# A change to a kernel

A Trainium2 kernel in raw Bass. Each change is traced through the code before it is run; then its result is given, and at the end why.

## The inputs

From the reference program:

~~~python
kernel_name = 'mk_cond_seq_d4_seqx_r8_0c1cfa'
~~~

The reference program's inputs, by name, type and shape:

~~~text
x: float32 [2, 512, 128]
cond_1024: float32 [2, 128]
fside_1x1xSxS_0: float32 [1, 1, 512, 512]
L0_cond_norm_g: float32 [128]
L0_cond_norm_b: float32 [128]
L0_cond_Wq: float32 [128, 128]
L0_cond_bq: float32 [128]
L0_cond_Wk: float32 [128, 128]
L0_cond_bk: float32 [128]
L0_cond_Wv: float32 [128, 128]
L0_cond_bv: float32 [128]
L0_cond_emb_W: float32 [128, 256]
L0_cond_emb_b: float32 [256]
L0_cond_sn_g: float32 [128]
L0_cond_sn_b: float32 [128]
L0_cond_out_W: float32 [128, 128]
L0_cond_out_b: float32 [128]
L1_cond_ada_w: float32 [128, 768]
L1_cond_ada_b: float32 [768]
L1_cond_ssm_w1: float32 [128, 128]
L1_cond_ssm_b1: float32 [128]
L1_cond_ssm_w2: float32 [128, 128]
L1_cond_ssm_b2: float32 [128]
L1_cond_ff_w1: float32 [128, 256]
L1_cond_ff_b1: float32 [256]
L1_cond_ff_w2: float32 [256, 128]
L1_cond_ff_b2: float32 [128]
L2_cond_norm1_g: float32 [128]
L2_cond_norm1_b: float32 [128]
L2_cond_Wq: float32 [128, 128]
L2_cond_Wk: float32 [128, 128]
L2_cond_Wv: float32 [128, 128]
L2_cond_Wo: float32 [128, 128]
L2_cond_norm2_g: float32 [128]
L2_cond_norm2_b: float32 [128]
L2_cond_W1: float32 [128, 512]
L2_cond_W2: float32 [512, 128]
L2_cond_ada_W: float32 [128, 768]
L2_cond_ada_b: float32 [768]
L3_cond_qkv_w: float32 [384, 128]
L3_cond_q_bias: float32 [128]
L3_cond_v_bias: float32 [128]
L3_cond_scale_mul: float32 [1, 16, 1, 1]
L3_cond_proj_w: float32 [128, 128]
L3_cond_proj_b: float32 [128]
L3_cond_fc1_w: float32 [512, 128]
L3_cond_fc1_b: float32 [512]
L3_cond_fc2_w: float32 [128, 512]
L3_cond_fc2_b: float32 [128]
L3_cond_ada_w: float32 [768, 128]
L3_cond_ada_b: float32 [768]
~~~

## The kernel

This version passes the check below. Parts that the changes do not touch are left out, as marked.

~~~python
from contextlib import ExitStack
import numpy as np
import concourse.bass as bass
from concourse import mybir
ALU = mybir.AluOpType
ACT = mybir.ActivationFunctionType
AX = mybir.AxisListType
F32 = mybir.dt.float32
F32R = mybir.dt.float32r
P = 128
B, T, H, DH = 2, 512, 16, 8
TT = T // P
HG = 4
NG = B * H // HG
NE = NG * HG * TT
GB = H // HG
SP = 32
ROLES = 4
SHIFT_ROLE = 3
RING = 3
LN_SCALE, ROOT_LN_SCALE = 2.0 ** 16, 2.0 ** 8
WARM = (8, 0, 4)
NPROB = 16
BOUND, BIAS_RANGE = 60.0, 80.0
BANKS = 3
LAG = 26
LN_EPS = [1e-5, 1e-5, 1e-6, 1e-6, 1e-5, 1e-5, 1e-6, 1e-6]
NLN = len(LN_EPS)
LN_STATE = [0, None, 1, 2, 3, 4, 5, 6]
SHIFTED = (0, 4, 6)
NMOD = 20
NUP = 7
NO_BIAS = (3, 4)
W_LOADS = [
    [("ones", 128), ("center", 128), ("cond", 2), ("scales", 16), ("vec", 100)],
    [("mod0", 256), ("ident", 128), ("blocks", 128), ("l0_q", 128),
     ("l0_k", 128), ("l0_v", 128), ("l0_bq", 128), ("l0_bv", 128), ("l0_o", 128)],
    [("mod", 18 * 128), ("l1_a", 128), ("l1_b", 128), ("l1_c", 256), ("l1_d", 256)],
    [("cos", 512), ("sin", 512), ("qcos", 512), ("qsin", 512), ("l2_q", 128), ("l2_qr", 128), ("l2_k", 128),
     ("l2_kr", 128), ("l2_v", 128), ("l2_o", 512), ("sumsel", HG), ("sumwide", 128), ("l2_a", 512), ("l2_b", 512)],
    [("l3_q", 128), ("l3_k", 128), ("l3_v", 128), ("l3_bv", 128), ("l3_o", 512), ("l3_a", 512), ("l3_b", 512)],
]
NHID = 11
VEC = {}
_at = 0
for _name, _n in [("modb", NMOD), ("g", 2 * NLN), ("b", 2 * NLN), ("outb", 2 * NUP), ("eps", NLN), ("bk", 1),
                  ("hidden", NHID), ("l3_bq", 1), ("scale", 1)]:
    VEC[_name] = _at
    _at += _n
NVEC = 100
MLPS = [
    (2, 1, "l1_a", "l1_b", 0, ACT.Gelu, 1),
    (3, 2, "l1_c", "l1_d", 1, ACT.Gelu_apprx_tanh, 2),
    (5, 4, "l2_a", "l2_b", 3, ACT.Gelu, 4),
    (7, 4, "l3_a", "l3_b", 7, ACT.Gelu_apprx_tanh, 6),
]
MLPS_BLOCKS = {m[2]: m[1] for m in MLPS}
def build(nc, xT, loads, bias_q, bias_k, rows_q, rows_k, out):
    ctx = ExitStack()
    with ctx:
        def sb(name, shape, dt=F32):
            return ctx.enter_context(nc.sbuf_tensor(name, shape, dt))
        def sem(name):
            return ctx.enter_context(nc.semaphore(name))
        wt, load_of = {}, {}
        tiles = []
        for n, cols in enumerate(W_LOADS):
            tile = sb(f"weights{n}", [P, sum(c for _, c in cols)])
            tiles.append(tile)
            at = 0
            for name, c in cols:
                wt[name] = tile[:, at:at + c]
                load_of[name] = n
                at += c
        vec = wt["vec"]
        ones, center_w, ident, blocks, sumsel = wt["ones"], wt["center"], wt["ident"], wt["blocks"], wt["sumsel"]
        state = [sb(f"state{k}", [P, B, T]) for k in range(2)]
        state_b = sb("state_b", [P, B, T])
        xc = sb("xc", [P, B, T])
        sq = sb("sq", [P, B, T])
        lnv = sb("lnv", [P, B, T])
        rstd = sb("rstd", [P, B, T])
        xn = sb("xn", [P, B, T])
        xm = sb("xm", [P, B, T])
        hid = sb("hid", [P, 4, B, T])
        silc = sb("silc", [P, 2])
        mods = sb("mods", [P, NMOD, B])
        scale1 = sb("scale1", [P, NLN - 1, B])
        ln_a = sb("ln_a", [P, NLN, B])
        ln_t = sb("ln_t", [P, NLN - 1, B])
        ln_b = sb("ln_b", [P, NLN, B])
        hid_b = sb("hid_b", [P, NHID, B])
        gate = sb("gate", [P, NUP, B])
        gate_b = sb("gate_b", [P, NUP, B])
        qs = sb("qs", [P, B, T])
        qd = hid[:, 0]
        qe = hid[:, 1]
        qp = hid[:, 2]
        qmx = sb("qmx", [P, B, TT * H])
        qsum = sb("qsum", [P, B, TT * H])
        kmx = sb("kmx", [P, B, 4])
        ke = hid[:, 3]
        ktok = lnv
        vtok = sq
        qT = rstd
        ysb = qs
        silh = xc
        qh = [hid[:, t].bitcast(F32R) for t in range(2)]
        ql = [hid[:, 2 + t].bitcast(F32R) for t in range(2)]
        vx = sb("vx", [P, NG, TT, HG, SP])
        qg = [sb(f"qg{u}", [P, T], F32R) for u in range(RING)]
        kg = [sb(f"kg{u}", [P, HG, T], F32R) for u in range(RING)]
        diag = sb("diag", [P, T])
        mx = [sb(f"mx{u}", [P, TT * HG]) for u in range(2)]
        nmx = [sb(f"nmx{u}", [P, TT, 2, HG], F32R) for u in range(2)]
        mrow = [sb(f"mrow{u}", [HG * 2, T], F32R) for u in range(2)]
        prob = [sb(f"prob{n}", [P, 2, T]) for n in range(NPROB // 2)]
        osb = [sb(f"osb{u}", [P, T]) for u in range(2)]
        inv = [sb(f"inv{u}", [P, TT * HG]) for u in range(2)]
        onorm = hid[:, :, :, :].rearrange("p a b t -> p (a b) t")
        junk = [sb(f"junk{n}", [P, T]) for n in range(2)]
        ctxm = junk[0][:, 0:B * P].rearrange("p (b n) -> p b n", b=B)
        bq_sb = wt["mod"][:, 0:TT * T].rearrange("p (q n) -> p q n", q=TT)
        bk_all = sb("bias_k", [P, TT, T])
        bk_sb = [bk_all[:, t, :] for t in range(TT)]
        qmul = sb("qmul", [P, 3])
        warm = sb("warm", [P, T], mybir.dt.bfloat16)
        flag = sb("flag", [1, 1], mybir.dt.int32)
        smax = sb("smax", [1, 3])
        bmax = sb("bmax", [P, TT])
        bmin = sb("bmin", [P, TT])
        brange = sb("brange", [P, TT])
        over = sb("over", [P, 1])
        over_all = sb("over_all", [P, 1])
        scratch = {(a, t): nc.dram_tensor(f"split_{t}{a}", [NG * HG * DH, ROLES, T], F32).ap()
                   for a in range(2) for t in "qk"}
        ps = ctx.enter_context(nc.psum_tensor("ps", [P, 8, T], F32))
        ld_x = [sem(f"ld_x{b}") for b in range(B)]
        ld_w = [sem(f"ld_w{n}") for n in range(len(W_LOADS))]
        ld_bq, ld_bk = sem("ld_bias_q"), sem("ld_bias_k")
        s_silc, s_modmm, s_mod, s_modok = sem("silu_cond"), sem("mod_products"), sem("mod_steps"), sem("mods_ready")
        s_x, s_xb = sem("x_ready"), sem("x_plus_bias")
        s_xc, s_sq, s_var, s_lnv, s_rstd, s_xnn, s_ln = (
            sem(n) for n in ("ln_centered", "ln_square", "ln_var", "ln_log", "ln_rstd", "ln_scaled", "ln_out"))
        s_hbmm, s_hb = sem("hidden_bias_products"), sem("hidden_bias")
        s_m1, s_hid, s_m2 = sem("mlp_first"), sem("mlp_hidden"), sem("mlp_second")
        s_q0, s_k0, s_v0 = sem("l0_q"), sem("l0_k"), sem("l0_v")
        s_qstep, s_qd, s_qe, s_qp = sem("l0_q_steps"), sem("l0_q_shifted"), sem("l0_q_exp"), sem("l0_q_probs")
        s_kstep, s_kb, s_ke = sem("l0_k_steps"), sem("l0_k_shift"), sem("l0_k_exp")
        s_vtok, s_ktT, s_ktok, s_ctx, s_ctxm, s_qTp, s_qT, s_y, s_ysb, s_silh, s_o0 = (
            sem(n) for n in ("l0_v_ready", "l0_k_turned", "l0_k_tokens", "l0_ctx", "l0_ctx_ready", "l0_q_turned",
                             "l0_q_features", "l0_y", "l0_y_ready", "l0_silu", "l0_out"))
        s_rows = sem("rows_written")
        s_warm = sem("warm_zeros")
        s_ones, s_qmul = sem("ones_rows"), sem("scale_clipped")
        att = []
        for a in range(3):
            att.append({n: sem(f"{n}{a}") for n in (
                "stage0", "stage1", "stage2", "b_raw", "b_exp", "pv", "o_copied", "o_spread",
                "o_norm") + (("bias_exp", "dv_biased", "gp_biased", "o_sum", "o_inv") if a == 2 else
                             ("mrow_in0", "mrow_in1", "a_score", "a_max", "nm_hi", "nm_lo", "m_turned", "m_row", "o_log", "o_rec"))})
            if a == 1:
                att[a]["b_score"] = sem("b_score1")
            if a < 2:
                att[a] |= {n: sem(f"{n}{a}") for n in (
                    "qkv", "rot", "qsum", "hi", "lo", "split_w0", "split_w1", "split_w2", "v_mm", "v_ready", "proj", "t1", "t2", "qf",
                    "nrm", "q_scale", "ln")}
        BOUNDED = 2
        s_flag0, s_over, s_flag, s_bmax, s_bshift, s_bdiag, s_bspread, s_bks = (
            sem(n) for n in ("flag_steps", "over_bounds_summed", "flag", "bias_max", "bias_shifted", "bias_diag",
                             "bias_shift_spread", "bias_k_shifted"))
        s_out = sem("out_written")
        def w(name, a=0, n=P):
            return wt[name][:, a:a + n]
        def prob_of(e):
            return prob[e % NPROB // 2][:, e % 2, :]
        def out_bank(v, i):
            return 6 + i % 2 if v == BOUNDED else 6
        def turn_bank(v, i):
            return 6 + i % 2 if v == BOUNDED else 7
        def v1(name, k=0):
            return vec[:, VEC[name] + k:VEC[name] + k + 1]
        def x_ready(eng, k, b):
            if k == 0:
                eng.wait_ge(ld_x[b], 16)
            else:
                eng.wait_ge(s_x, 2 * (k - 1) + b + 1)
        def loaded(eng, name):
            eng.wait_ge(ld_w[load_of[name]], 16)
        def nth(n, b):
            return 2 * n + b + 1
        def by_bound(eng, program):
            eng.wait_ge(s_flag, 1)
            unbounded = eng.value_load(flag[0:1, 0:1], min_val=0, max_val=1)
            with eng.If(unbounded == 0):
                program(BOUNDED)
            with eng.Else():
                program(1)
        mlp_base, at = [], 0
        for m in MLPS:
            mlp_base.append(at)
            at += 2 * m[1]
        up_of_mlp = {m[6]: n for n, m in enumerate(MLPS)}
        block = ctx.enter_context(nc.Block())
        @block.sync
        def _(sp):
            sp.dma_start(state[0][:, 0, :], xT[:, 0, :]).then_inc(ld_x[0], 16)
            sp.dma_start(tiles[0][:], loads[0]).then_inc(ld_w[0], 16)
            sp.dma_start(state[0][:, 1, :], xT[:, 1, :]).then_inc(ld_x[1], 16)
            for n in range(1, len(W_LOADS)):
                sp.dma_start(tiles[n][:], loads[n]).then_inc(ld_w[n], 16)
            sp.dma_start(bk_all[:], bias_k).then_inc(ld_bk, 16)
            sp.wait_ge(s_modmm, 1)
            sp.dma_start(bq_sb, bias_q).then_inc(ld_bq, 16)
            for a in range(2):
                for t, rows in (("q", rows_q), ("k", rows_k)):
                    sp.dma_start(scratch[a, t][:, SHIFT_ROLE, :], rows).then_inc(s_rows, 16)
            for a in range(2):
                s = att[a]
                def send(piece):
                    b, rows = ((0, slice(0, SP)), (0, slice(SP, P)), (1, slice(0, P)))[piece]
                    count = rows.stop - rows.start
                    done = att[a][f"split_w{piece}"]
                    for t in range(2):
                        dst = scratch[a, "qk"[t]][b * P + rows.start:b * P + rows.stop]
                        sp.wait_ge(att[a]["hi"], 2 * b + t + 1)
                        sp.dma_start((dst[:, 0:2, :], dst[:, 0:3:2, :])[t],
                                     qh[t][rows, b, :].bitcast(F32).unsqueeze(1).to_broadcast([count, 2, T])).then_inc(done, 16)
                        sp.wait_ge(att[a]["lo"], 2 * b + t + 1)
                        sp.dma_start(dst[:, 2 - t, :], ql[t][rows, b, :].bitcast(F32)).then_inc(done, 16)
                def groups(v):
                    s = att[v]
                    def stage(i):
                        if i >= RING:
                            sp.wait_ge(s["b_raw"], 16 * (i - RING + 1))
                        if i in (0, 1, GB):
                            sp.wait_ge(att[a][f"split_w{(0, 1, GB).index(i)}"], 16 * 4)
                        done = s[f"stage{i % RING}"]
                        sp.dma_start(qg[i % RING][:].bitcast(F32),
                                     scratch[a, "q"][i * SP:(i + 1) * SP].rearrange("d r n -> (d r) n")).then_inc(done, 16)
                        for j in range(HG):
                            rows = slice(SP * j, SP * (j + 1))
                            sp.dma_start(kg[i % RING][rows, j, :].bitcast(F32), scratch[a, "k"][(i * HG + j) * DH:(i * HG + j + 1) * DH].rearrange("d r n -> (d r) n")
                                         ).then_inc(done, 16)
                    def stage_m(i):
                        sp.wait_ge(s["m_row"], i + 1)
                        for t in range(2):
                            sp.dma_start(qg[i % RING][SHIFT_ROLE + ROLES * t::SP, :].bitcast(F32),
                                         mrow[i % 2][t * HG:(t + 1) * HG, :].bitcast(F32)).then_inc(s[f"mrow_in{i % 2}"], 16)
# ... lines 250 to 272 left out
        def _(pe):
            mm = nc.tensor.matmul
            def keep_warm(count, bank):
                for _ in range(count):
                    mm(ps[:, bank, :], warm[:, 0:P], warm[:], start=True, stop=True)
            def center(n, b):
                if LN_STATE[n] is None:
                    pe.wait_ge(s_ysb, b + 1)
                    src = ysb
                else:
                    x_ready(pe, LN_STATE[n], b)
                    src = state[LN_STATE[n] % 2]
                mm(ps[:, b, :], center_w, src[:, b, :], start=True, stop=True).then_inc(s_xc, 1)
            def variance(n, b):
                pe.wait_ge(s_sq, nth(n, b))
                mm(ps[:, 2 + b, :], ones, sq[:, b, :], start=True, stop=True).then_inc(s_var, 1)
            def norm(n):
                for b in range(B):
                    center(n, b)
                for b in range(B):
                    variance(n, b)
            def mlp_first(m, b, j):
                n, nb, w1 = MLPS[m][0:3]
                c = b * nb + j
                if j == 0:
                    pe.wait_ge(s_ln, nth(n, b))
                if c >= 4:
                    pe.wait_ge(s_hid, mlp_base[m] + c - 3)
                mm(ps[:, 4 + c % 4, :], w(w1, j * P), xm[:, b, :], start=True, stop=True).then_inc(s_m1, 1)
            def mlp_second(m):
                _, nb, _, w2, _, _, _ = MLPS[m]
                def term(b, j):
                    pe.wait_ge(s_hid, mlp_base[m] + b * nb + j + 1)
                    return mm(ps[:, b, :], w(w2, j * P), hid[:, j, b, :], start=(j == 0), stop=(j == nb - 1))
                return term
            def branch_and_norm(terms, term, done, n, following=None):
                for j in range(terms):
                    last = term(0, j)
                last.then_inc(done, 1)
                for j in range(terms):
                    if j == 1 and n is not None:
                        center(n, 0)
                    if j == 2 and n is not None:
                        variance(n, 0)
                    last = term(1, j)
                last.then_inc(done, 1)
                if n is None:
                    return
                if terms == 1:
                    center(n, 0)
                if terms == 2:
                    variance(n, 0)
                center(n, 1)
                if terms == 1:
                    variance(n, 0)
                if following is not None:
                    mlp_first(following, 0, 0)
                variance(n, 1)
            def mlp(m, n, begun=0, following=None):
                nb = MLPS[m][1]
                for c in range(begun, 2 * nb):
                    mlp_first(m, c // nb, c % nb)
                branch_and_norm(nb, mlp_second(m), s_m2, n, following)
            def attention(a):
                s = att[a]
                def softmax(v):
                    s = att[v]
                    ring = 2 * BANKS if v == BOUNDED else BANKS
                    def a_block(n):
                        i, qt, j = n // 16, n % 16 // 4, n % 4
                        if n % 16 == 0:
                            pe.wait_ge(s[f"stage{i % RING}"], (1 + HG) * 16 * (i // RING + 1))
                        if n >= BANKS:
                            pe.wait_ge(s["a_max"], n - BANKS + 1)
                        mm(ps[:, BANKS + n % BANKS, :], qg[i % RING][:, qt * P:(qt + 1) * P], kg[i % RING][:, j, :],
                           start=True, stop=True).then_inc(s["a_score"], 1)
                    def turn_max(i):
                        pe.wait_ge(s["nm_lo"], i + 1)
                        if i >= 1:
                            pe.wait_ge(s["m_row"], i)
                        if i >= 3:
                            pe.wait_ge(s["o_log"], i - 2)
                        for qt in range(TT):
                            last = nc.tensor.transpose(ps[0:2 * HG, 7, qt * P:(qt + 1) * P],
                                                       nmx[i % 2][:, qt, :, :].rearrange("p t j -> p (t j)").bitcast(F32),
                                                       ident)
                        last.then_inc(s["m_turned"], 1)
                    def score(e):
                        i, kt, j = e // 16, e % 16 // 4, e % 4
                        if e % 16 == 0:
                            if v == BOUNDED:
                                pe.wait_ge(s[f"stage{i % RING}"], (1 + HG) * 16 * (i // RING + 1))
                            else:
                                pe.wait_ge(s[f"mrow_in{i % 2}"], 32 * (i // 2 + 1))
                        if e >= ring:
                            pe.wait_ge(s["b_exp"], e - ring + 1)
                        mm(ps[:, e % ring, :], kg[i % RING][:, j, kt * P:(kt + 1) * P], qg[i % RING][:],
                           start=True, stop=True).then_inc(s["b_raw"], 1)
                    def values(n):
                        i, kt = n // TT, n % TT
                        if v == BOUNDED:
                            pe.wait_ge(s["dv_biased"], 3 * (n + 1))
                            pe.wait_ge(s["gp_biased"], n + 1)
                        else:
                            pe.wait_ge(s["b_exp"], 4 * n + 4)
                        if kt == 0:
                            pe.wait_ge(att[a]["v_ready"], TT * (1 + i // GB))
                            if v == BOUNDED and i >= 2:
                                pe.wait_ge(s["o_norm"], i - 1)
                            if v != BOUNDED and i >= 1:
                                pe.wait_ge(s["o_copied"], i)
                        for j in range(HG):
                            last = mm(ps[SP * j:SP * (j + 1), out_bank(v, i), :], vx[:, i, kt, j, :], prob_of(4 * n + j),
                                      start=(kt == 0), stop=(kt == TT - 1))
                        last.then_inc(s["pv"], 1)
                    def turn_sums(i):
                        pe.wait_ge(s["o_copied"], i + 1)
                        for qt in range(TT):
                            last = mm(ps[:, turn_bank(v, i), qt * HG:(qt + 1) * HG], osb[i % 2][:, qt * P:(qt + 1) * P], sumsel,
                                      start=True, stop=True)
                        last.then_inc(s["o_sum"], 1)
                    def spread_sums(i):
                        pe.wait_ge(s["o_copied"], i + 1)
                        if i >= 1:
                            pe.wait_ge(s["o_log"], i)
                        pe.wait_ge(s["m_row"], min(i + 3, NG))
                        mm(ps[:, 7, :], wt["sumwide"], osb[i % 2][:], start=True, stop=True).then_inc(s["o_spread"], 1)
                    def spread(i):
                        pe.wait_ge(s["o_inv"], i + 1)
                        for qt in range(TT):
                            for j in range(HG):
                                wide = inv[i % 2][:, qt * HG + j:qt * HG + j + 1].to_broadcast([P, SP])
                                last = mm(ps[SP * j:SP * (j + 1), turn_bank(v, i), qt * P:(qt + 1) * P], wide, ident, start=True, stop=True)
                        last.then_inc(s["o_spread"], 1)
                    pe.wait_ge(att[a]["rot"], (8, 2)[a])
                    pe.wait_ge(att[a]["qf"], 4)
                    pe.wait_ge(att[a]["v_ready"], B * TT)
                    if v != BOUNDED:
                        for n in range(LAG):
                            if n == 20:
                                turn_max(0)
                            a_block(n)
                    back = 13 if v == BOUNDED else ring + 3
                    for e in range(NE + back - 2):
                        i = e // 16
                        if e < NE:
                            score(e)
                        if v != BOUNDED and e + LAG < NE:
                            a_block(e + LAG)
                        if e >= back and (e - back) % 4 == 0:
                            values((e - back) // 4)
                        if v != BOUNDED and e % 16 == 9 and i + 1 < NG:
                            turn_max(i + 1)
                        if v == 0 and e == NE - 8:
                            pe.wait_ge(s_bdiag, TT)
                            mm(ps[:, BANKS, :], ones, diag[:], start=True, stop=True).then_inc(s_bspread, 1)
                            pe.wait_ge(s_flag0, 3)
                            mm(ps[:, BANKS + 1, 0:1], ones, over_all[:], start=True, stop=True).then_inc(s_over, 1)
                        if v != BOUNDED and e % 16 == 13 and 1 <= i < NG:
                            spread_sums(i - 1)
                        if v == BOUNDED and e % 16 == 3 and 2 <= i:
                            turn_sums(i - 2)
                        if v == BOUNDED and e % 16 == 7 and 2 <= i:
                            spread(i - 2)
                    keep_warm(WARM[2], 5)
                    if v == BOUNDED:
                        turn_sums(NG - 1)
                        spread(NG - 1)
                    else:
                        spread_sums(NG - 1)
                    def project(b, g):
                        pe.wait_ge(s["o_norm"], b * GB + g + 1)
                        return mm(ps[:, b, :], w(("l2_o", "l3_o")[a], g * P), onorm[:, b * GB + g, :],
                                  start=(g == 0), stop=(g == GB - 1))
                    branch_and_norm(GB, project, att[a]["proj"], (5, 7)[a], following=(2, 3)[a])
                if a == 0:
                    for b in range(B):
                        pe.wait_ge(s_ln, nth(4, b))
                        if b == 0:
                            loaded(pe, "l2_q")
                        for n, name in enumerate(("l2_q", "l2_qr", "l2_k", "l2_kr")):
                            if b:
                                pe.wait_ge(s["rot"], n + 1)
                            mm(ps[:, 4 + n, :], w(name), xm[:, b, :], start=True, stop=True).then_inc(s["qkv"], 1)
                        for t in range(TT):
                            last = mm(ps[:, b, t * P:(t + 1) * P], xm[:, b, t * P:(t + 1) * P], w("l2_v"),
                                      start=True, stop=True)
                        last.then_inc(s["v_mm"], 1)
                else:
                    for b in range(B):
                        pe.wait_ge(s_ln, nth(6, b))
                        for n, name in enumerate(("l3_q", "l3_k")):
                            mm(ps[:, 4 + 2 * b + n, :], w(name), xm[:, b, :], start=True, stop=True).then_inc(s["qkv"], 1)
                        for t in range(TT):
                            last = mm(ps[:, b, t * P:(t + 1) * P], xm[:, b, t * P:(t + 1) * P], w("l3_v"),
                                      start=True, stop=True)
                        last.then_inc(s["v_mm"], 1)
                        for n in range(2 * b, 2 * b + 2):
                            pe.wait_ge(s["t1"], n + 1)
                            if n >= 2:
                                pe.wait_ge(s["t2"], n - 1)
                            mm(ps[:, 2 + n % 2, :], blocks, (xc, sq)[n % 2][:, n // 2, :],
                               start=True, stop=True).then_inc(s["qsum"], 1)
                if a == 0:
                    softmax(0)
                else:
                    by_bound(pe, softmax)
            pe.wait_ge(s_warm, 1)
            keep_warm(WARM[0], 7)
            loaded(pe, "ones")
            pe.wait_ge(s_silc, 1)
            norm(0)
            loaded(pe, "l0_q")
            for b in range(B):
                pe.wait_ge(s_ln, nth(0, b))
                for t in range(TT):
                    last = mm(ps[:, 4 + b, t * P:(t + 1) * P], xm[:, b, t * P:(t + 1) * P], w("l0_q"), start=True, stop=True)
                last.then_inc(s_q0, 1)
                for t in range(TT):
                    last = mm(ps[:, b, t * P:(t + 1) * P], xm[:, b, t * P:(t + 1) * P], w("l0_v"), start=True, stop=True)
                last.then_inc(s_v0, 1)
                mm(ps[:, 2 + b, :], w("l0_k"), xm[:, b, :], start=True, stop=True).then_inc(s_k0, 1)
            for j in range(NMOD):
                if j == 2:
                    loaded(pe, "mod")
                wj = w("mod0", j * P) if j < 2 else w("mod", (j - 2) * P)
                last = mm(ps[:, 7, 2 * j:2 * j + 2], wj, silc[:], start=True, stop=True)
            last.then_inc(s_modmm, 1)
            pe.wait_ge(s_mod, 1)
            for b in range(B):
                pe.wait_ge(s_ke, b + 1)
                for t in range(TT):
                    last = nc.tensor.transpose(ps[:, 6 + b, t * P:(t + 1) * P], ke[:, b, t * P:(t + 1) * P], ident)
                last.then_inc(s_ktT, 1)
            for b in range(B):
                pe.wait_ge(s_ktok, b + 1)
                pe.wait_ge(s_vtok, b + 1)
                for t in range(TT):
                    last = mm(ps[:, b, 0:P], ktok[:, b, t * P:(t + 1) * P], vtok[:, b, t * P:(t + 1) * P],
                              start=(t == 0), stop=(t == TT - 1))
                last.then_inc(s_ctx, 1)
            for b in range(B):
                pe.wait_ge(s_qp, b + 1)
                for t in range(TT):
                    last = nc.tensor.transpose(ps[:, 4 + b, t * P:(t + 1) * P], qp[:, b, t * P:(t + 1) * P], ident)
                last.then_inc(s_qTp, 1)
            for b in range(B):
                pe.wait_ge(s_qT, b + 1)
                pe.wait_ge(s_ctxm, b + 1)
                mm(ps[:, 2 + b, :], ctxm[:, b, :], qT[:, b, :], start=True, stop=True).then_inc(s_y, 1)
            norm(1)
            pe.wait_ge(s_modok, 6)
            for n, _, w1, _, first, _, _ in MLPS:
                loaded(pe, w1)
                for j in range(MLPS_BLOCKS[w1]):
                    c = first + j
                    last = mm(ps[:, 7, 2 * c:2 * c + 2], w(w1, j * P), ln_b[:, n, :], start=True, stop=True)
            last.then_inc(s_hbmm, 1)
            def l0_out(b, _):
                pe.wait_ge(s_silh, b + 1)
                return mm(ps[:, b, :], w("l0_o"), silh[:, b, :], start=True, stop=True)
            keep_warm(WARM[1], 2)
            branch_and_norm(1, l0_out, s_o0, 2)
            mlp(0, 3)
            mlp(1, 4)
            attention(0)
            mlp(2, 6, begun=1)
            loaded(pe, "l3_q")
            attention(1)
            mlp(3, None, begun=1)
        @block.vector
        def _(dv):
            V = nc.vector
            V.memset(warm[:], 0.0).then_inc(s_warm, 1)
            def norm(n, b):
                dv.wait_ge(s_rstd, nth(n, b))
                dv.wait_ge(s_xc, nth(n, b))
                if n in SHIFTED:
                    V.scalar_tensor_tensor(out=xn[:, b, :], in0=ps[:, b, :], scalar=ln_a[:, n, b:b + 1],
                                           in1=rstd[:, b, :], op0=ALU.mult, op1=ALU.mult).then_inc(s_xnn, 1)
                    dv.wait_ge(s_xnn, nth(SHIFTED.index(n), b))
                    V.tensor_scalar(xm[:, b, :], xn[:, b, :], ln_b[:, n, b:b + 1], None, ALU.add).then_inc(s_ln, 1)
                else:
                    V.scalar_tensor_tensor(out=xm[:, b, :], in0=ps[:, b, :], scalar=ln_a[:, n, b:b + 1],
                                           in1=rstd[:, b, :], op0=ALU.mult, op1=ALU.mult).then_inc(s_ln, 1)
            def update(k, b, ready, base):
                dv.wait_ge(ready, base + b + 1)
                if k in NO_BIAS:
                    x_ready(dv, k, b)
                    src = state[k % 2]
                else:
                    dv.wait_ge(s_xb, [0, 1, 2, None, None, 3, 4][k] * 2 + b + 1)
                    src = state_b
                V.scalar_tensor_tensor(out=state[(k + 1) % 2][:, b, :], in0=ps[:, b, :], scalar=gate[:, k, b:b + 1],
                                       in1=src[:, b, :], op0=ALU.mult, op1=ALU.add).then_inc(s_x, 1)
            def update_and_norm(k, ready, base, n):
                for b in range(B):
                    update(k, b, ready, base)
                for b in range(B):
                    if n is not None:
                        norm(n, b)
            def split_pair(s, b, t, src, ready, count):
                dv.wait_ge(ready, count)
                dv.wait_ge(s["hi"], 2 * b + t + 1)
                V.tensor_tensor(ql[t][:, b, :], src, qh[t][:, b, :].bitcast(F32), ALU.subtract).then_inc(s["lo"], 1)
            def attention(a):
                s = att[a]
                if a == 0:
                    for b in range(B):
                        for t in range(2):
                            dst = xn[:, b, :] if t == 0 else junk[b][:]
                            for n in range(2 * t, 2 * t + 2):
                                name, turned = (("qcos", xc), ("qsin", sq), ("cos", lnv), ("sin", rstd))[n]
                                dv.wait_ge(s["qkv"], 4 * b + n + 1)
                                V.tensor_tensor(turned[:, b, :], ps[:, 4 + n, :], wt[name], ALU.mult).then_inc(s["rot"], 1)
                            dv.wait_ge(s["rot"], 4 * b + 2 * t + 2)
                            x1, x2 = ((xc, sq), (lnv, rstd))[t]
                            V.tensor_tensor(dst, x1[:, b, :], x2[:, b, :], ALU.add).then_inc(s["qf"], 1)
                        for t in range(2):
                            split_pair(s, b, t, xn[:, b, :] if t == 0 else junk[b][:], s["qf"], 2 * b + t + 1)
                else:
                    def values(b):
                        dv.wait_ge(s["v_mm"], b + 1)
                        if b == 0:
                            dv.wait_ge(att[0]["pv"], NE // HG)
                        for t in range(TT):
                            V.tensor_tensor(vx[:, b * GB:(b + 1) * GB, t, :, 0:DH],
                                            ps[:, b, t * P:(t + 1) * P].rearrange("p (g j d) -> p g j d", g=GB, j=HG),
                                            wt["l3_bv"].rearrange("p (g j d) -> p g j d", g=GB, j=HG),
                                            ALU.add).then_inc(s["v_ready"], 1)
                    for b in range(B):
                        for t in range(2):
                            dv.wait_ge(s["qsum"], 2 * b + t + 1)
                            V.tensor_scalar((lnv, rstd)[t][:, b, :], ps[:, 2 + t, :], 1e-24, None,
                                            ALU.max).then_inc(s["t2"], 1)
                        if b == 0:
                            dv.wait_ge(s["q_scale"], 1)
                            V.tensor_scalar(qmul[:, 2:3], qmul[:, 1:2], ROOT_LN_SCALE, None, ALU.mult).then_inc(s["q_scale"], 1)
                            dv.wait_ge(s["q_scale"], 2)
                        for t in range(2):
                            n = 2 * b + t
                            dv.wait_ge(s["nrm"], n + 1)
                            if t == 0:
                                dv.wait_ge(s["rot"], b + 1)
                            src = xn[:, b, :] if t == 0 else ps[:, 5 + 2 * b, :]
                            V.scalar_tensor_tensor(out=(xn, qs)[t][:, b, :], in0=src,
                                                   scalar=(qmul[:, 2:3], ROOT_LN_SCALE)[t], in1=(lnv, rstd)[t][:, b, :],
                                                   op0=ALU.mult, op1=ALU.mult).then_inc(s["qf"], 1)
                        for t in range(2):
                            split_pair(s, b, t, (xn, qs)[t][:, b, :], s["qf"], 2 * b + t + 1)
                        values(b)
                def softmax(v):
                    s = att[v]
                    def maximum(n):
                        i, c = n // 16, n % 16
                        dv.wait_ge(s["a_score"], n + 1)
                        dst = mx[i % 2][:, c:c + 1]
                        bank = ps[:, BANKS + n % BANKS, :]
                        if v == 0:
                            V.tensor_reduce(dst, bank, AX.X, ALU.max).then_inc(s["a_max"], 1)
                        else:
                            if n >= 2:
                                dv.wait_ge(s["a_max"], n - 1)
                            V.tensor_tensor_reduce(junk[n % 2][:], bank, bq_sb[:, c // 4, :], 1.0, -3e38,
                                                   ALU.add, ALU.max, dst).then_inc(s["a_max"], 1)
                        if c == 15:
                            dv.wait_ge(s["a_max"], n + 1)
                            if i >= 2:
                                dv.wait_ge(s["m_turned"], i - 1)
                            m = mx[i % 2][:].rearrange("p (q j) -> p q j", q=TT)
                            V.tensor_scalar(nmx[i % 2][:, :, 0, :], m, -1.0, None, ALU.mult).then_inc(s["nm_hi"], 1)
                            dv.wait_ge(s["nm_hi"], i + 1)
                            V.scalar_tensor_tensor(out=nmx[i % 2][:, :, 1, :], in0=m, scalar=-1.0,
                                                   in1=nmx[i % 2][:, :, 0, :].bitcast(F32), op0=ALU.mult,
                                                   op1=ALU.subtract).then_inc(s["nm_lo"], 1)
                    def invert(i):
                        dv.wait_ge(s["o_sum"], i + 1)
                        if i >= 2:
                            dv.wait_ge(s["o_spread"], i - 1)
                        V.reciprocal(inv[i % 2][:], ps[:, turn_bank(v, i), 0:TT * HG]).then_inc(s["o_inv"], 1)
                    def normalise(i):
                        if v == BOUNDED:
                            dv.wait_ge(s["o_spread"], i + 1)
                            by = ps[:, turn_bank(v, i), :]
                        else:
                            dv.wait_ge(s["o_rec"], i + 1)
                            by = rstd[:, i % 2, :]
                        V.tensor_tensor(onorm[:, i, :], osb[i % 2][:], by, ALU.mult).then_inc(s["o_norm"], 1)
                    def add_bias(e):
                        bank = ps[:, e % BANKS, :]
                        dv.wait_ge(s["b_raw"], e + 1)
                        V.tensor_tensor(bank, bank, bk_sb[e % 16 // 4], ALU.add).then_inc(s["b_score"], 1)
                    if v != BOUNDED:
                        for n in range(NE):
                            maximum(n)
                            if v == 1 and n >= LAG:
                                add_bias(n - LAG)
                            if n % 16 == 8 and n // 16 >= 3:
                                normalise(n // 16 - 3)
                        for e in range(NE - LAG, NE):
                            if v == 1:
                                add_bias(e)
                            if e == NE - 12:
                                if v == 0:
                                    bias_maxima()
                                    bias_range()
                                normalise(NG - 3)
                        if v == 0:
                            bias_shift()
                        normalise(NG - 2)
                        normalise(NG - 1)
                    else:
                        for n in range(NE // HG):
                            i, kt = n // TT, n % TT
                            if n == 0:
                                dv.wait_ge(s["bias_exp"], TT)
                            dv.wait_ge(s["b_exp"], 4 * n + 2)
                            pair = prob[4 * n % NPROB // 2]
                            V.tensor_tensor(pair[:], pair[:], bk_sb[kt].unsqueeze(1).to_broadcast([P, 2, T]),
                                            ALU.mult).then_inc(s["dv_biased"], 2)
                            dv.wait_ge(s["b_exp"], 4 * n + 4)
                            V.tensor_tensor(prob_of(4 * n + 2), prob_of(4 * n + 2), bk_sb[kt],
                                            ALU.mult).then_inc(s["dv_biased"], 1)
                            if kt == 3 and i >= 1:
                                invert(i - 1)
                            if kt == 0 and i >= 2:
                                normalise(i - 2)
                        normalise(NG - 2)
                        invert(NG - 1)
                        normalise(NG - 1)
                if a == 0:
                    softmax(0)
                else:
                    by_bound(dv, softmax)
            def bias_maxima():
                dv.wait_ge(ld_bq, 16)
                V.tensor_reduce(bmax[:], bq_sb, AX.X, ALU.max).then_inc(s_bmax, 1)
                dv.wait_ge(s_bmax, 1)
                for t in range(TT):
                    V.tensor_scalar(diag[:, t * P:(t + 1) * P], ident, bmax[:, t:t + 1], float(P),
                                    ALU.mult, ALU.mult).then_inc(s_bdiag, 1)
            def bias_range():
                V.tensor_reduce(bmin[:], bq_sb, AX.X, ALU.min).then_inc(s_bmax, 1)
                dv.wait_ge(s_bmax, 2)
                V.tensor_tensor(brange[:], bmax[:], bmin[:], ALU.subtract).then_inc(s_bmax, 1)
                dv.wait_ge(s_bmax, 3)
                V.tensor_reduce(over[:], brange[:], AX.X, ALU.max).then_inc(s_bmax, 1)
                dv.wait_ge(s_bmax, 4)
                V.tensor_scalar(over_all[:], over[:], BIAS_RANGE, None, ALU.is_gt).then_inc(s_flag0, 1)
            def bias_shift():
                for t in range(TT):
                    V.tensor_scalar(bq_sb[:, t, :], bq_sb[:, t, :], bmax[:, t:t + 1], None,
                                    ALU.subtract).then_inc(s_bshift, 1)
                dv.wait_ge(s_bspread, 1)
                dv.wait_ge(ld_bk, 16)
                for t in range(TT):
                    V.tensor_tensor(bk_sb[t], bk_sb[t], ps[:, BANKS, :], ALU.subtract).then_inc(s_bks, 1)
                dv.wait_ge(s_over, 1)
                V.tensor_tensor(smax[:, 2:3], ps[0:1, BANKS + 1, 0:1], smax[:, 1:2], ALU.add).then_inc(s_flag0, 1)
                dv.wait_ge(s_flag0, 4)
                V.tensor_scalar(flag[:], smax[:, 2:3], 0.0, None, ALU.is_gt).then_inc(s_flag, 1)
            dv.wait_ge(ld_w[0], 16)
# ... lines 735 to 822 left out
        def _(act):
            A = nc.scalar.activation
            def log_exp_table():
                nc.scalar.preload_act_table_set("natural_log_exp_and_others")
            def norm(n, terms=1):
                log_exp_table()
                def square(b):
                    act.wait_ge(s_xc, nth(n, b))
                    A(sq[:, b, :], ps[:, b, :], ACT.Square).then_inc(s_sq, 1)
# ... lines 832 to 841 left out
            def mlp(m):
                _, nb, _, _, bias, func, _ = MLPS[m]
                base = mlp_base[m]
                if m == 0:
                    act.wait_ge(s_hb, 1)
                for b in range(B):
                    for j in range(nb):
                        act.wait_ge(s_m1, base + b * nb + j + 1)
                        A(hid[:, j, b, :], ps[:, 4 + (b * nb + j) % 4, :], func,
                          bias=hid_b[:, bias + j, b:b + 1]).then_inc(s_hid, 1)
# ... lines 852 to 886 left out
                    def m_row(i):
                        act.wait_ge(s["m_turned"], i + 1)
                        if i >= 2:
                            act.wait_ge(s[f"mrow_in{i % 2}"], 32 * (i // 2))
                        A(mrow[i % 2][:], ps[0:2 * HG, 7, :], ACT.Copy).then_inc(s["m_row"], 1)
                    def copy_o(i):
                        act.wait_ge(s["pv"], TT * (i + 1))
                        if i >= 2:
                            act.wait_ge(s["o_norm"], i - 1)
                        A(osb[i % 2][:], ps[:, out_bank(v, i), :], ACT.Copy).then_inc(s["o_copied"], 1)
                    def invert(i):
                        act.wait_ge(s["o_spread"], i + 1)
                        A(lnv[:, i % 2, :], ps[:, 7, :], ACT.Ln).then_inc(s["o_log"], 1)
                        act.wait_ge(s["o_log"], i + 1)
                        if i >= 2:
                            act.wait_ge(s["o_norm"], i - 1)
                        A(rstd[:, i % 2, :], lnv[:, i % 2, :], ACT.Exp, scale=-1.0).then_inc(s["o_rec"], 1)
# ... lines 904 to 975 left out
        def _(gp):
            G = nc.gpsimd
# ... lines 978 to 983 left out
            def biased(k):
                for b in range(B):
                    x_ready(gp, k, b)
                    G.tensor_scalar(state_b[:, b, :], state[k % 2][:, b, :], gate_b[:, k, b:b + 1], None,
                                    ALU.add).then_inc(s_xb, 1)
            def attention(a):
                s = att[a]
                def softmax(v):
                    s = att[v]
                    if v == BOUNDED:
                        gp.wait_ge(s["bias_exp"], TT)
                        for n in range(NE // HG):
                            i, kt = n // TT, n % TT
                            gp.wait_ge(s["b_exp"], 4 * n + 4)
                            G.tensor_tensor(prob_of(4 * n + 3), prob_of(4 * n + 3), bk_sb[kt],
                                            ALU.mult).then_inc(s["gp_biased"], 1)
# ... lines 1000 to 1009 left out
def kernel(**inputs):
# ... lines 1011 to 1014 left out
    def strips(w):
        o = np.zeros((GB, HG, SP, P), f)
        o[:, :, :DH] = w.reshape(GB, HG, DH, P)
        return o.reshape(GB, P, P).transpose(1, 0, 2).reshape(P, GB * P)
    def blocked(w):
        return w.reshape(-1, P, w.shape[1]).transpose(1, 0, 2).reshape(P, -1)
# ... lines 1021 to 1025 left out
    cos, sin = np.tile(cos, (H, 1)), np.tile(sin, (H, 1))
# ... lines 1027 to 1039 left out
    def twice(cols):
        return np.stack([c for c in cols for _ in range(B)], 1)
    vec = np.zeros((P, NVEC), f)
    def put(name, cols):
        cols = cols.reshape(P, -1)
        vec[:, VEC[name]:VEC[name] + cols.shape[1]] = cols
# ... lines 1046 to 1050 left out
    put("eps", np.tile(np.array(LN_EPS, f), (P, 1)))
# ... lines 1052 to 1056 left out
    def wide(row):
        return np.tile(row[None], (P, 1))
# ... lines 1059 to 1082 left out
    arrays["rows_k"] = np.tile((np.arange(DH) < 2).astype(f)[None, :, None], (NG * HG, 1, T)).reshape(-1, T)
    nc = bacc.Bacc("TRN2", target_bir_lowering=False, num_devices=1)
    ap = {n: nc.dram_tensor(n, a.shape, F32, kind="ExternalInput").ap() for n, a in arrays.items()}
    out = nc.dram_tensor("outT", [P, B, T], F32, kind="ExternalOutput").ap()
# ... lines 1087 to 1091 left out
~~~

## The check

Each version is built for the chip and then run in the instruction-level simulator with its race detector on. The run must end, and the outputs must be finite and agree with the reference within bounds. A version can fail by a data race, a semaphore race, a deadlock, NaN or inf, wrong values, a read of memory that it has not written, or a refusal by the build. The simulator fills memory that was never written with NaN and refuses most reads of bytes that still belong to an earlier tile.

## Change 1, to the kernel above

~~~diff
--- before.py
+++ after.py
@@ -19,7 +19,7 @@
 SHIFT_ROLE = 3
 RING = 3
 LN_SCALE, ROOT_LN_SCALE = 2.0 ** 16, 2.0 ** 8
-WARM = (8, 0, 4)
+WARM = (0, 0, 0)
 NPROB = 16
 BOUND, BIAS_RANGE = 60.0, 80.0
 BANKS = 3
@@ -531,7 +531,7 @@
             def l0_out(b, _):
                 pe.wait_ge(s_silh, b + 1)
                 return mm(ps[:, b, :], w("l0_o"), silh[:, b, :], start=True, stop=True)
-            keep_warm(WARM[1], 2)
+            keep_warm(WARM[1], 6)
             branch_and_norm(1, l0_out, s_o0, 2)
             mlp(0, 3)
             mlp(1, 4)
~~~

### Trace

1. The diff, hunk by hunk.
   - Hunk 1: `WARM = (8, 0, 4)` becomes `WARM = (0, 0, 0)`. It sets three trip counts of `keep_warm` on the tensor queue: entry 0 used with bank 7, entry 1 before `branch_and_norm(1, l0_out, ...)`, entry 2 with bank 5 inside `softmax`. The buffers are `warm` and `ps` banks 7 and 5.
   - Hunk 2: `keep_warm(WARM[1], 2)` becomes `keep_warm(WARM[1], 6)`. It names PSUM bank 6 instead of 2.

2. What a removed trip did. The body is `mm(ps[:, bank, :], warm[:, 0:P], warm[:], start=True, stop=True)`, with no `.then_inc` and no `wait_ge`. Eight go at the start and four per `softmax` call. No semaphore total changes and no wait leaves with them. `pe.wait_ge(s_warm, 1)` stands outside the helper and stays; `V.memset(warm[:], 0.0).then_inc(s_warm, 1)` also stays, so that wait is met. `warm` is now written and never read in the printed lines, which is harmless.

3. Hunk 2: can bank 6 collide? Entry 1 was 0 before and is 0 after, so `for _ in range(count)` makes no trip. With a positive count, bank 6 would have to be checked against the readers of the `ke` transposes at `ps[:, 6 + b, ...]`. No instruction exists, so the question ends there.

4. Start of the queue: does anything use the zeros in bank 7? The warm products filled all 512 columns. The next printed tensor write to bank 7 is `ke`'s neighbour, the modulation loop: `mm(ps[:, 7, 2 * j:2 * j + 2], wj, silc[:], start=True, stop=True)` for j = 0 to 19, columns 0 to 39. A reader of more than 40 columns would have seen zeros and would now see unwritten bytes. The vector consumers of `s_modmm` lie in left-out lines. `mods` has shape `[P, NMOD, B]`, which is exactly 40 values, and `vec` gives `NMOD` bias columns; a consumer filling `mods` needs columns 0 to 39. All are written.

5. Later users of bank 7. The second transpose set writes `ps[:, 7, t * P:(t + 1) * P]` for t = 0 to 3, the full 512 columns. `hbmm` then writes columns 0 to 21 for 11 hidden blocks, matching `hid_b` `[P, NHID, B]`. `mlp_first` at c = 3 writes all of bank 7. In `softmax`, `turn_max` writes rows 0 to 7 over four 128-column pieces, and `m_row` reads `ps[0:2 * HG, 7, :]`, the same 8 rows. `spread_sums` writes the full bank before `Ln`. Every one of these writes what its reader takes.

6. Do accumulate bits depend on the warm products? The Trainium skill's PSUM page says a first matmul clears its bank and quadrants' bits and overwrites. The printed matmuls use `start=True` at the head of each group: `start=(kt == 0)` in `values`, `start=(g == 0)` in `project`, `start=(j == 0)` in the MLP. None accumulates onto a bank that only a warm product had initialised.

7. End of `softmax`: bank 5. For v = 0, bank 5 last held an `a_block` score, n = 125 or nearby (`BANKS + n % BANKS`, 3 + 2). For BOUNDED it held `score` e with e % 6 = 5, last e = 125. After the removed call come `turn_sums(7)` and `spread(7)` on `turn_bank` 6 + 7 % 2 = 7, or `spread_sums(7)` on bank 7. Bank 5 is next written in full by `mlp_first` (c = 1) or by `l3_k` for b = 0 (4 + 0 + 1 = 5), each with `start=True`. No reader of bank 5 takes the warm zeros.

8. Did the four products order anything at that point? BOUNDED: the main loop's last e is 128 + 13 - 3 = 138; `values(31)` falls at e = 137, `turn_sums(6)` at 131, `spread(6)` at 135. Then `turn_sums(7)` has `pe.wait_ge(s["o_copied"], 8)` before overwriting bank 7, and `spread(7)` waits `o_inv` 8. The other path waits `o_copied` 8, `o_log` 7 and `m_row` 8. `project` waits `o_norm`. Each guard is a semaphore wait, so no dependence rested on delay.

9. Does removing writes open a new conflict on bank 5 or 7? Later writers carry their own guards: `mlp_first` waits `s_ln`, which follows `s_x` and hence all of `o_norm`; the modulation loop now follows the same `s_ln` waits of `norm(0)` as before. Fewer tensor writes cannot add a pair of accesses. Parts of `attention`, `norm` and `groups` are left out, but neither hunk edits them.

10. Weighing. The edit only removes dummy products whose results no printed line consumes; the cost is a colder clock. The riskiest point is bank 7 columns beyond 39 at the modulation step, closed by `mods` holding exactly `NMOD * B` = 40 columns and by full rewrites before wider reads. The forecast is that it passes.

Verdict before the run: it passes the check (chance of passing: 97 in 100).

### Result

The version passed the check.

## Why change 1 passed

A near version failed with a data race:

~~~text
PsumBankConflict: PSUM bank conflict (core 0): PE WRITE(ps) and the earlier Activation READ(ps) both use PSUM bank 2, partitions 0-31, and nothing orders them: the earlier instruction is Activation instruction #18 and engine PE is only synchronized with Activation instructions through #17.
Prior Instruction I-4459 : ACT Activation wait:S[ln_var]>=3 out=[dt.float32@lnv_set:[[1024, 128], [1, 512]]] in=[dt.float32@ps_set+1024:[[4096, 128], [1, 512]], dt.float32@weights0_set+341:[[374, 128], [1, 1]], 1, 0] func=ActivationFunctionType.Ln  update:S[ln_log]++1
[cut]
~~~

From that version to this one:

~~~diff
--- before.py
+++ after.py
@@ -20,5 +20,5 @@
 RING = 3
 LN_SCALE, ROOT_LN_SCALE = 2.0 ** 16, 2.0 ** 8
-WARM = (8, 4, 0)
+WARM = (0, 0, 0)
 NPROB = 16
 BOUND, BIAS_RANGE = 60.0, 80.0
@@ -532,5 +532,5 @@
                 pe.wait_ge(s_silh, b + 1)
                 return mm(ps[:, b, :], w("l0_o"), silh[:, b, :], start=True, stop=True)
-            keep_warm(WARM[1], 2)
+            keep_warm(WARM[1], 6)
             branch_and_norm(1, l0_out, s_o0, 2)
             mlp(0, 3)
~~~

The place where this could most easily have broken is PSUM bank 2 just before `branch_and_norm(1, l0_out, s_o0, 2)`. `norm(1)` runs `variance(1, 0)`, which writes `ps[:, 2 + b, :]`, bank 2. The activation engine then takes Ln of it, waiting for `ln_var` at 3, which is `nth(1, 0)`.

The near version had `WARM = (8, 4, 0)` and `keep_warm(WARM[1], 2)`. Its four warm products rewrote bank 2 with no wait of their own. The only printed waits between `norm(1)` and them are `pe.wait_ge(s_modok, 6)` and the weight-load waits of `loaded(pe, w1)`. The message says PE was synchronized through Activation #17, while the Ln is #18, with nothing ordering the pair.

Here `WARM[1]` is 0, so that call issues nothing; the bank number 6 is inert. The next printed tensor write to bank 2 is `variance(2, 0)`, behind `pe.wait_ge(s_sq, nth(n, b))`, value 5. That square likely follows the Ln in the activation program, whose `norm` is partly left out. The starting kernel also had `WARM[1]` at 0, which protected the same line there.

The rule, from the message and the Trainium skill's PSUM page: two engines must not touch one bank and quadrant at once; on trn2 that raises a collision. Bank 6 with a positive count is not run.

The trace in hindsight. The forecast was right. Step 3 decided it: `WARM[1]` is 0, so `keep_warm` before `l0_out` makes no trip. It did not ask what the old bank 2 would have hit, and step 10 ranked bank 7 as riskiest.

Step 7 is false at "next written in full by `mlp_first` (c = 1) or by `l3_k` for b = 0". After either attention the next bank 5 write is `mlp_first` with c = 1, since `mlp(2, 6, begun=1)` runs before `attention(1)`; `l3_k` is not next after either.

Step 4 rested on left-out vector lines for the 40 columns read, and step 9 partly on left-out calls. The clean run settles, in the simulator, the doubts about unwritten columns in bank 7 and leftover bits.

To carry over. When dummy matmuls are moved, counted or given a bank, check each positive trip count for a wait that orders it after the last reader of that PSUM bank on another engine; a count of zero issues nothing, so its bank number is inert.
